# A change to a kernel

A Trainium2 kernel in raw Bass. Each change is traced through the code before it is run; then its result is given, and at the end why.

## The inputs

From the reference program:

~~~python
kernel_name = 'mk_gnn_preln_d1_gnn_r64_dbebd1'
_drawn_inputs = setup_inputs
def setup_inputs(seed: int=0):
    np.random.seed(seed)
    _w = jnp.asarray
    def _rec_inputs():
        import jax
        import jax.numpy as jnp
        _gk = jax.random.key(seed)
        x = -8.776e-05 + 1 * jax.random.normal(jax.random.fold_in(_gk, 1), (50000, 512), jnp.float32)
        src = jax.random.randint(jax.random.fold_in(_gk, 2), (12500,), 0, 50000, jnp.int32)
        dst = jnp.minimum((50000 * jax.random.uniform(jax.random.fold_in(_gk, 3), (12500,)) ** 2.0).astype(jnp.int32), 49999)
        _o = jnp.argsort(dst, stable=True)
        src = src[_o]
        dst = dst[_o]
        return (x, src, dst)
    x, src, dst = _rec_inputs()
    def _L0_gnn_setup():
        import jax, jax.numpy as jnp
        import numpy as np
        N_NODES = 10000
        N_EDGES = 2500
        D_FEAT = 512
        OUT_CH = 512
        key = jax.random.key(seed)
        k1, k2, k3, k4 = jax.random.split(key, 4)
        x = jax.random.normal(k1, (N_NODES, D_FEAT), dtype=jnp.float32)
        edge_index = jax.random.randint(k2, (N_EDGES, 2), 0, N_NODES, dtype=jnp.int64)
        W = jax.random.normal(k3, (OUT_CH, 2 * D_FEAT), dtype=jnp.float32) / np.sqrt(2 * D_FEAT)
        b = jax.random.normal(k4, (OUT_CH,), dtype=jnp.float32) * 0.01
        return {'x': x, 'edge_index': edge_index, 'num_local_nodes': N_NODES, 'W': W, 'b': b}
    _L0_gnn_all = _L0_gnn_setup()
    _L0_gnn_in = {k: v for k, v in _L0_gnn_all.items() if k in ('W', 'b')}
    del _L0_gnn_all
    return {'x': x, 'src': src, 'dst': dst, 'L0_gnn_W': _L0_gnn_in['W'], 'L0_gnn_b': _L0_gnn_in['b']}
def setup_inputs(seed=0):
    import zlib
    import numpy as np
    out = dict(_drawn_inputs(seed))
    spreads = {}
    factors = {'L0_gnn_b': 8.0}
    for name, (base, spread) in spreads.items():
        noise = np.random.default_rng([zlib.crc32(name.encode()), seed]).standard_normal(out[name].shape)
        drawn = base * np.exp(spread * noise) if base else spread * noise
        out[name] = jnp.asarray(drawn.astype(out[name].dtype))
    for name, factor in factors.items():
        out[name] = (out[name] * factor).astype(out[name].dtype)
    return out
~~~

## The kernel

This version passes the check below. Parts that the changes do not touch are left out, as marked.

~~~python
import concourse.bass as bass
from concourse import mybir
from contextlib import ExitStack
def gnn_message_passing_kernel(
    nc: bass.Bass,
    x: bass.AP,
    node_cols: bass.AP,
    src_rows: bass.AP,
    w_chunks: bass.AP,
    bias: bass.AP,
    out: bass.AP,
):
    F32 = mybir.dt.float32
    F32R = mybir.dt.float32r
    I32 = mybir.dt.int32
    ALU = mybir.AluOpType
    ACT = mybir.ActivationFunctionType
    P = 128
    N, D = x.shape
    TILES = node_cols.shape[1] // 2
    OUT = bias.shape[1]
    SIDES = 2
    KD = D // P
    K = SIDES * KD
    EPS = 1e-5
    TRIPLES = 12
    FIRST3 = TILES - 2 - 3 * TRIPLES
    GROUPS = ([(f, 2) for f in range(0, FIRST3, 2)] + [(f, 3) for f in range(FIRST3, TILES - 2, 3)]
              + [(TILES - 2, 2)])
    W_LOADS = 4
    W_FIRST = 2
    W_POOL = 5
    XS = 8
    RAMP = 4
    RING = 52
    FIRST_ADD = 56
    ROWS = 4
    LANES = 32
    COPY_RUNS = 16
    COPY_ROWS = COPY_RUNS * 25
    COPIES = N // COPY_ROWS
    COPY_SLOTS = 5
    COPY_AHEAD = 3
    SMALL_ROUNDS = 2
    SMALL_PIECE = 5 * D * 4
# ... lines 46 to 48 left out
    with ctx:
        def sb(name, shape, dt):
            return ctx.enter_context(nc.sbuf_tensor(name, shape, dt))
        def ps(name, shape):
            return ctx.enter_context(nc.psum_tensor(name, shape, F32))
        def sem(name):
            return ctx.enter_context(nc.semaphore(name))
        w_hi = sb("w_hi", [P, K, OUT], F32R)
        w_lo = sb("w_lo", [P, K, OUT], F32R)
        bias_bc = sb("bias_bc", [P, OUT], F32)
# ... lines 59 to 65 left out
        eps = sb("eps", [P, 1], F32)
        warm = sb("warm", [P, 1], F32)
        add_i = sb("add_i", [P, TILES], I32)
        xg = sb("xg", [P, XS, SIDES, D], F32)
        stats = sb("stats", [P, 2, SIDES, 6], F32)
        mean_var = sb("mean_var", [P, 2, SIDES, 2], F32)
        std = sb("std", [P, 2, SIDES], F32)
        rough = sb("rough", [P, 2, SIDES], F32)
        newton = sb("newton", [P, 2, 3, SIDES], F32)
        rstd = sb("rstd", [P, 2, SIDES], F32)
        neg_mean = sb("neg_mean", [P, 2, SIDES], F32)
        ht_hi = sb("ht_hi", [P, 2, SIDES, KD * P], F32R)
        ht_lo = sb("ht_lo", [P, 2, SIDES, KD * P], F32R)
        row_lanes = sb("row_lanes", [P, ROWS, 2 * P], I32)
        src_row = sb("src_row", [P, 3 * P], I32)
# ... lines 81 to 84 left out
        zb = sb("zb", [P, OUT], F32)
        m_hi = sb("m_hi", [P, 3, OUT], F32R)
        m_lo = sb("m_lo", [P, 3, OUT], F32R)
        ring = sb("ring", [P, RING, OUT], F32)
        ht_ps = [[ps(f"ht_ps{b}{s}", [P, KD * P]) for s in range(SIDES)] for b in range(2)]
        z_ps = [ps(f"z_ps{b}", [P, OUT]) for b in range(2)]
        agg_ps = [ps(f"agg_ps{b}", [P, OUT]) for b in range(2)]
        nodes_loaded = sem("nodes_loaded")
        w_loaded = [sem(f"w_loaded{n}") for n in range(W_LOADS)]
# ... lines 94 to 98 left out
        x_arrived = [sem(f"x_arrived{b}") for b in range(XS)]
        first_arrived = [sem(f"first_arrived{s}") for s in range(SIDES)]
        first_mean = sem("first_mean")
        first_std = sem("first_std")
        first_rstd = sem("first_rstd")
        lanes_made = sem("lanes_made")
        row_arrived = [sem(f"row_arrived{b}") for b in range(ROWS)]
        row_spread = sem("row_spread")
        scattered = sem("scattered")
        src_cast = sem("src_cast")
        w_hi_ready = sem("w_hi_ready")
# ... lines 110 to 112 left out
        var_ready = sem("var_ready")
        std_ready = sem("std_ready")
        rstd_done = sem("rstd_done")
        mean_ready = sem("mean_ready")
        centred = sem("centred")
        h_ready = sem("h_ready")
        transposed = sem("transposed")
        hi_ready = sem("hi_ready")
        lo_ready = sem("lo_ready")
        mm_done = sem("mm_done")
        biased = sem("biased")
        mhi_ready = sem("mhi_ready")
        mlo_ready = sem("mlo_ready")
        same_ready = sem("same_ready")
        counted = sem("counted")
# ... lines 128 to 132 left out
        def place(t, b):
            if not isinstance(t, int) or t < FIRST3:
                return b, t - b, 2
            if t >= TILES - 2:
                return 1 - b, t - b, 2
            pos = (t - FIRST3) % 3
            return pos, t - pos, 3
        def sums_before(t, b):
            pos, first, size = place(t, b)
            if isinstance(t, int) and first == 0:
                return 0
            last = place(first - 1, 1)[2] if isinstance(t, int) else 2
            return first - last + min(pos + 1, last)
        block = ctx.enter_context(nc.Block(no_gpsimd_drain=True))
        @block.sync
        def _(sp):
            sp.dma_start(node_i[:, :], node_cols).then_inc(nodes_loaded, 16)
            w_of = w_chunks.rearrange("p (k o) -> p k o", o=OUT)
            for n in range(W_LOADS):
# ... lines 152 to 155 left out
                sp.dma_start(ring[:, ks, :], w_of[:, ks, :]).then_inc(w_loaded[n], 16)
            sp.dma_start(bias_bc[:, :], bias.to_broadcast([P, OUT])).then_inc(bias_loaded, 16)
            out_runs = out[0:N, :].rearrange("(c a b) d -> c a (b d)", a=COPY_RUNS, c=COPIES)
            x_runs = x.rearrange("(c a b) d -> c a (b d)", a=COPY_RUNS, c=COPIES)
            rounds = COPIES // COPY_SLOTS
            def copy(n, j, piece=None):
                if j >= COPY_AHEAD:
                    sp.wait_ge(copied[j - COPY_AHEAD], 16 * (n + 1))
                elif not (isinstance(n, int) and n == 0):
                    sp.wait_ge(copied[j - COPY_AHEAD + COPY_SLOTS], 16 * n)
                sp.dma_start(out_runs[COPY_SLOTS * n + j], x_runs[COPY_SLOTS * n + j], max_dma_last_dim=piece
                             ).then_inc(copied[j], 16)
# ... lines 168 to 177 left out
        def _(pool):
            def gather_side(t, s):
                b = t % XS
                if s == 0 and t >= RAMP:
                    pool.wait_ge(transposed, SIDES * (max(t - XS, (t - RAMP + 1) // 2) + 1))
                if t == 0 and s == 0:
                    pool.wait_ge(nodes_loaded, 16)
                column = s * TILES + t
                nc.gpsimd.indirect_dma_start(
                    out=xg[:, b, s, :], out_offset=None, in_=x,
                    in_offset=bass.IndirectOffsetOnAxis(ap=node_i[:, column:column + 1], axis=0),
                    bounds_check=last_node, oob_is_err=False
                ).then_inc(first_arrived[s] if t == 0 else x_arrived[b], 16)
            def add(group):
                first, size = GROUPS[group]
                if group == 0:
                    for j in range(COPY_SLOTS):
                        pool.wait_ge(copied[j], 16 * (COPIES // COPY_SLOTS))
                else:
                    pool.wait_ge(scattered, 16 * first)
                if group < len(GROUPS) - 1:
                    pool.wait_ge(add_ready, first + size)
                for t in range(first, first + size):
                    if group == len(GROUPS) - 1:
# ... lines 202 to 206 left out
                    nc.gpsimd.indirect_dma_start(
                        out=out, out_offset=bass.IndirectOffsetOnAxis(ap=add_i[:, t:t + 1], axis=0),
                        in_=ring[:, t % RING, :], in_offset=None, bounds_check=last_row,
                        compute_op=ALU.add).then_inc(scattered, 16)
            nc.gpsimd.memset(row_lanes[:, :, :], 0).then_inc(lanes_made, 1)
            last_node = pool.to_reg(N - 1)
            last_row = pool.to_reg(N + 3 * P - 1)
            nc.gpsimd.iota(spare_i[:, :], pattern=[[P, 3]], base=N, channel_multiplier=1).then_inc(spare_made, 1)
            nc.gpsimd.memset(eps[:, :], EPS).then_inc(eps_made, 1)
            pool.wait_ge(consts, 2)
            nc.gpsimd.affine_select(out=identity[:, :], in_=identity[:, :], compare_op=ALU.not_equal, fill=1.0,
# ... lines 218 to 221 left out
            for t in range(FIRST_ADD):
                if t == RAMP:
                    for k in range(W_POOL, K):
                        pool.wait_ge(w_hi_ready, k + 1)
                        nc.gpsimd.tensor_tensor(w_lo[:, k, :], ring[:, k, :], w_hi[:, k, :].bitcast(F32),
                                                ALU.subtract).then_inc(w_rest_ready, 1)
# ... lines 228 to 240 left out
        def _(dve):
            def statistics(t, m):
                b = m % 2
                dve.wait_ge(x_arrived[m], 4 * (t - m) + (0 if m == 0 else 32))
                for s in range(SIDES):
                    nc.vector.bn_stats(stats[:, b, s, :], xg[:, m, s, :]).then_inc(stats_done, 1)
            def aggregate(t, b):
                if isinstance(t, int):
                    dve.wait_ge(stats_done, SIDES * (t + 1))
                for s in range(SIDES):
                    nc.vector.bn_aggr(mean_var[:, b, s, :], stats[:, b, s, :]).then_inc(var_ready, 1)
                dve.wait_ge(var_ready, SIDES * (t + 1))
                nc.vector.tensor_scalar(neg_mean[:, b, :], mean_var[:, b, :, 0], -1.0, None, ALU.mult
                                        ).then_inc(mean_ready, 1)
            def scales(t, b):
                dve.wait_ge(std_ready, t + 1)
                nc.vector.reciprocal(rough[:, b, :], std[:, b, :]).then_inc(rstd_done, 1)
                dve.wait_ge(rstd_done, 5 * t + 1)
                nc.vector.scalar_tensor_tensor(out=newton[:, b, 0, :], in0=mean_var[:, b, :, 1], scalar=EPS,
                                               in1=rough[:, b, :], op0=ALU.add, op1=ALU.mult
                                               ).then_inc(rstd_done, 1)
                dve.wait_ge(rstd_done, 5 * t + 2)
                nc.vector.tensor_tensor(newton[:, b, 1, :], newton[:, b, 0, :], rough[:, b, :], ALU.mult
                                        ).then_inc(rstd_done, 1)
                dve.wait_ge(rstd_done, 5 * t + 3)
                nc.vector.tensor_scalar(newton[:, b, 2, :], newton[:, b, 1, :], -0.5, 1.5, ALU.mult, ALU.add
                                        ).then_inc(rstd_done, 1)
                dve.wait_ge(rstd_done, 5 * t + 4)
                nc.vector.tensor_tensor(rstd[:, b, :], newton[:, b, 2, :], rough[:, b, :], ALU.mult
                                        ).then_inc(rstd_done, 1)
            def low_parts(t, b):
                for s in range(SIDES):
                    dve.wait_ge(hi_ready, SIDES * t + s + 1)
                    nc.vector.tensor_tensor(ht_lo[:, b, s, :], ht_ps[b][s][:, :], ht_hi[:, b, s, :].bitcast(F32),
                                            ALU.subtract).then_inc(lo_ready, 1)
            def add_bias(t, b):
                dve.wait_ge(mm_done, t + 1)
                if not isinstance(t, int):
                    dve.wait_ge(stats_done, SIDES * (t + 4))
                nc.vector.tensor_tensor(zb[:, :], z_ps[b][:, :], bias_bc[:, :], ALU.add).then_inc(biased, 1)
            def same_source(t, m):
                b = m % 2
                pos, first, size = place(t, b)
                if size == 3:
                    if b == 0 or pos == 0:
                        dve.wait_ge(row_arrived[m // 2], 2 * (t - m) + 16)
                    nc.vector.stream_shuffle(src_row[:, pos * P:(pos + 1) * P], row_lanes[:, m // 2, b * P:(b + 1) * P],
                                             [0] * LANES).then_inc(row_spread, 1)
                    dve.wait_ge(row_spread, t + 1)
                elif isinstance(t, int) and t == TILES - 2:
                    dve.wait_ge(row_arrived[m // 2], 2 * (t - m) + 16)
                    for half in range(2):
                        nc.vector.stream_shuffle(src_row[:, half * P:(half + 1) * P],
                                                 row_lanes[:, m // 2, (1 - half) * P:(2 - half) * P], [0] * LANES
                                                 ).then_inc(row_spread, 1)
                    dve.wait_ge(row_spread, t + 2)
                elif b == 0:
                    dve.wait_ge(row_arrived[m // 2], 2 * (t - m) + 16)
                    nc.vector.stream_shuffle(src_row[:, 0:2 * P], row_lanes[:, m // 2, :], [0] * LANES
                                             ).then_inc(row_spread, 2)
                    dve.wait_ge(row_spread, t + 2)
                if not (isinstance(t, int) and t < 2):
                    dve.wait_ge(agg_done, sums_before(t, b))
                width = (pos + 1) * P
                block = pos * (pos + 1) // 2
                row = src_row[:, 0:width]
                mine = src_f[:, bass.ds(t, 1)]
                nc.vector.tensor_scalar(same[:, block:block + pos + 1, :].rearrange("p a j -> p (a j)"), row, mine,
                                        None, ALU.is_equal).then_inc(same_ready, 1)
                nc.vector.scalar_tensor_tensor(out=found[:, 0:width], in0=row, scalar=mine,
                                               in1=earlier[:, 3 * P - width:], op0=ALU.is_equal, op1=ALU.mult,
                                               accum_out=count[:, b:b + 1]).then_inc(counted, 1)
            def lanes(t, b):
                dve.wait_ge(counted, t + 1)
                nc.vector.scalar_tensor_tensor(out=move[:, b:b + 1], in0=count[:, b:b + 1], scalar=0.5,
                                               in1=to_spare[:, bass.ds(t, 1)], op0=ALU.is_gt, op1=ALU.mult
                                               ).then_inc(moved, 1)
                dve.wait_ge(moved, t + 1)
                nc.vector.tensor_tensor(add_i[:, bass.ds(t, 1)], move[:, b:b + 1], src_f[:, bass.ds(t, 1)],
                                        ALU.add).then_inc(add_ready, 1)
            def message_low(t, b):
                pos = place(t, b)[0]
                dve.wait_ge(mhi_ready, t + 1)
                nc.vector.scalar_tensor_tensor(out=m_lo[:, pos, :], in0=zb[:, :], scalar=0.0,
                                               in1=m_hi[:, pos, :].bitcast(F32), op0=ALU.max, op1=ALU.subtract
                                               ).then_inc(mlo_ready, 1)
            def step(s, m):
                b = m % 2
                def has(d):
                    return not isinstance(s, int) or 0 <= s + d < TILES
                if has(2):
                    statistics(s + 2, (m + 2) % XS)
                if has(-1):
                    add_bias(s - 1, 1 - b)
                if has(2):
                    aggregate(s + 2, b)
                if has(-1):
                    same_source(s - 1, (m - 1) % XS)
                if isinstance(s, int) and s == 0:
                    low_parts(1, 1)
                if has(2):
                    scales(s + 2, b)
                if has(1) and not (isinstance(s, int) and s == 0):
                    low_parts(s + 1, 1 - b)
                if has(-1):
                    message_low(s - 1, 1 - b)
                    lanes(s - 1, 1 - b)
            nc.vector.memset(identity[:, :], 0.0).then_inc(consts, 1)
            nc.vector.memset(earlier[:, :], 1.0).then_inc(consts, 1)
            dve.wait_ge(nodes_loaded, 16)
            dve.wait_ge(spare_made, 1)
# ... lines 352 to 354 left out
            for b in range(2):
                nc.vector.scalar_tensor_tensor(out=to_spare[:, b:FIRST3:2], in0=src_f[:, b:FIRST3:2], scalar=-1.0,
                                               in1=spare_f[:, b:b + 1].to_broadcast([P, FIRST3 // 2]),
                                               op0=ALU.mult, op1=ALU.add).then_inc(src_cast, 1)
            for b in range(3):
                nc.vector.scalar_tensor_tensor(out=to_spare[:, FIRST3 + b:TILES - 2:3],
                                               in0=src_f[:, FIRST3 + b:TILES - 2:3], scalar=-1.0,
                                               in1=spare_f[:, b:b + 1].to_broadcast([P, TRIPLES]),
                                               op0=ALU.mult, op1=ALU.add).then_inc(src_cast, 1)
            nc.vector.scalar_tensor_tensor(out=to_spare[:, TILES - 2:], in0=src_f[:, TILES - 2:], scalar=-1.0,
                                           in1=spare_f[:, 0:2], op0=ALU.mult, op1=ALU.add).then_inc(src_cast, 1)
            def w_low_parts(first, end):
                for k in range(first, end):
                    dve.wait_ge(w_hi_ready, k + 1)
                    nc.vector.tensor_tensor(w_lo[:, k, :], ring[:, k, :], w_hi[:, k, :].bitcast(F32),
                                            ALU.subtract).then_inc(w_lo_ready, 1)
            def first_moments(s, mean_sem):
                dve.wait_ge(first_arrived[s], 16)
                nc.vector.bn_stats(stats[:, 0, s, :], xg[:, 0, s, :]).then_inc(stats_done, 1)
                dve.wait_ge(stats_done, s + 1)
                nc.vector.bn_aggr(mean_var[:, 0, s, :], stats[:, 0, s, :]).then_inc(var_ready, 1)
                dve.wait_ge(var_ready, s + 1)
                nc.vector.tensor_scalar(neg_mean[:, 0, s:s + 1], mean_var[:, 0, s, 0:1], -1.0, None, ALU.mult
                                        ).then_inc(mean_sem, 1)
            def first_scale(s, std_sem, rstd_sem):
                near = rough[:, 0, s:s + 1]
                dve.wait_ge(std_sem, 1)
                nc.vector.reciprocal(near, std[:, 0, s:s + 1]).then_inc(rstd_sem, 1)
                dve.wait_ge(rstd_sem, 1)
                nc.vector.scalar_tensor_tensor(out=newton[:, 0, 0, s:s + 1], in0=mean_var[:, 0, s, 1:2], scalar=EPS,
                                               in1=near, op0=ALU.add, op1=ALU.mult).then_inc(rstd_sem, 1)
                dve.wait_ge(rstd_sem, 2)
                nc.vector.tensor_tensor(newton[:, 0, 1, s:s + 1], newton[:, 0, 0, s:s + 1], near, ALU.mult
                                        ).then_inc(rstd_sem, 1)
                dve.wait_ge(rstd_sem, 3)
                nc.vector.tensor_scalar(newton[:, 0, 2, s:s + 1], newton[:, 0, 1, s:s + 1], -0.5, 1.5, ALU.mult,
                                        ALU.add).then_inc(rstd_sem, 1)
                dve.wait_ge(rstd_sem, 4)
                nc.vector.tensor_tensor(rstd[:, 0, s:s + 1], newton[:, 0, 2, s:s + 1], near, ALU.mult
                                        ).then_inc(rstd_sem, 1)
            def first_low_part(s):
                dve.wait_ge(hi_ready, s + 1)
                nc.vector.tensor_tensor(ht_lo[:, 0, s, :], ht_ps[0][s][:, :], ht_hi[:, 0, s, :].bitcast(F32),
                                        ALU.subtract).then_inc(lo_ready, 1)
            w_low_parts(0, W_FIRST)
            first_moments(0, first_mean)
            first_scale(0, first_std, first_rstd)
            first_moments(1, mean_ready)
            first_scale(1, std_ready, rstd_done)
            first_low_part(0)
            w_low_parts(W_FIRST, KD)
            first_low_part(1)
            statistics(1, 1)
            aggregate(1, 1)
            w_low_parts(KD, W_POOL)
            scales(1, 1)
            dve.wait_ge(bias_loaded, 16)
            dve.wait_ge(consts, 4)
            dve.wait_ge(src_cast, 8)
# ... lines 414 to 424 left out
        def _(act):
            def load_row(t, slot):
                act.dma_start(row_lanes[0::LANES, slot, :],
                              src_rows[0:1, bass.ds(t * P, 2 * P)].to_broadcast([P // LANES, 2 * P])
                              ).then_inc(row_arrived[slot], 16)
            def w_high_parts(first, end):
                for k in range(first, end):
                    if k % (K // W_LOADS) == 0:
                        act.wait_ge(w_loaded[k // (K // W_LOADS)], 16)
                    nc.scalar.copy(w_hi[:, k, :], ring[:, k, :]).then_inc(w_hi_ready, 1)
            def high_parts(t, b):
                for s in range(SIDES):
                    act.wait_ge(transposed, SIDES * t + s + 1)
                    if s == 0 and not (isinstance(t, int) and t < 2):
                        act.wait_ge(mm_done, t - 1)
                    nc.scalar.copy(ht_hi[:, b, s, :], ht_ps[b][s][:, :]).then_inc(hi_ready, 1)
            def centre(t, m):
                b = m % 2
                act.wait_ge(mean_ready, t + 1)
                for s in range(SIDES):
                    nc.scalar.activation(xg[:, m, s, :], xg[:, m, s, :], ACT.Relu, bias=neg_mean[:, b, s:s + 1]
                                         ).then_inc(centred, 1)
            def divide(t, m):
                b = m % 2
                act.wait_ge(rstd_done, 5 * (t + 1))
                for s in range(SIDES):
                    act.wait_ge(centred, SIDES * t + s + 1)
                    nc.scalar.activation(xg[:, m, s, :], xg[:, m, s, :], ACT.Copy, scale=rstd[:, b, s:s + 1]
                                         ).then_inc(h_ready, 1)
            def deviation(t, b):
                act.wait_ge(var_ready, SIDES * (t + 1))
                nc.scalar.activation(std[:, b, :], mean_var[:, b, :, 1], ACT.Sqrt, bias=eps[:, :]
                                     ).then_inc(std_ready, 1)
            def message_high(t, b):
                act.wait_ge(biased, t + 1)
                if not (isinstance(t, int) and t < 2):
                    act.wait_ge(agg_done, sums_before(t, b))
                nc.scalar.activation(m_hi[:, place(t, b)[0], :], zb[:, :], ACT.Relu).then_inc(mhi_ready, 1)
            def store_sum(t, bank, again):
                act.wait_ge(agg_done, t + 1)
                slot = t - RING if again else t
                nc.scalar.copy(ring[:, bass.ds(slot, 1), :].rearrange("p a o -> p (a o)"), agg_ps[bank][:, :]
                               ).then_inc(ring_filled, 1)
            def store_pair(t, again):
                if again:
                    act.wait_ge(scattered, 16 * (t - RING) + 32)
                for b in range(2):
                    store_sum(t + b, b, again)
            def step(s, m, again=False):
                b = m % 2
                def has(d):
                    return not isinstance(s, int) or 0 <= s + d < TILES
                triple = isinstance(s, int) and FIRST3 <= s - 4 < TILES - 2 and (s - 4 - FIRST3) % 3 == 0
                if triple:
                    act.wait_ge(scattered, 16 * (s - 1 - RING))
                    store_sum(s - 4, 0, True)
                    store_sum(s - 3, 1, True)
                    if s == TILES - 1:
                        store_sum(s - 2, 0, True)
                if has(1):
                    high_parts(s + 1, 1 - b)
                if has(-1):
                    message_high(s - 1, 1 - b)
                if has(2):
                    deviation(s + 2, b)
                    centre(s + 2, (m + 2) % XS)
                if triple and s < TILES - 1:
                    store_sum(s - 2, 0, True)
                if b and has(-3) and place(s - 3, 0)[2] == 2:
                    store_pair(s - 3, again)
                if b and has(-3) and has(2 * ROWS - 2):
                    act.wait_ge(counted, s - 1)
                    load_row(s + 2 * ROWS - 3, (m - 3) % XS // 2)
                if has(2):
                    divide(s + 2, (m + 2) % XS)
            act.wait_ge(lanes_made, 1)
            for pair in range(ROWS):
                load_row(2 * pair, pair)
            act.wait_ge(eps_made, 1)
            nc.scalar.activation(warm[:, :], eps[:, :], ACT.Sqrt)
            w_high_parts(0, W_FIRST)
            def first_centre(s, mean_sem, std_sem):
                act.wait_ge(var_ready, s + 1)
                nc.scalar.activation(std[:, 0, s:s + 1], mean_var[:, 0, s, 1:2], ACT.Sqrt, bias=eps[:, :]
                                     ).then_inc(std_sem, 1)
                act.wait_ge(mean_sem, 1)
                nc.scalar.activation(xg[:, 0, s, :], xg[:, 0, s, :], ACT.Relu, bias=neg_mean[:, 0, s:s + 1]
                                     ).then_inc(centred, 1)
            def first_divide(s, rstd_sem):
                act.wait_ge(rstd_sem, 5)
                act.wait_ge(centred, s + 1)
                nc.scalar.activation(xg[:, 0, s, :], xg[:, 0, s, :], ACT.Copy, scale=rstd[:, 0, s:s + 1]
                                     ).then_inc(h_ready, 1)
            def first_high_part(s):
                act.wait_ge(transposed, s + 1)
                nc.scalar.copy(ht_hi[:, 0, s, :], ht_ps[0][s][:, :]).then_inc(hi_ready, 1)
            first_centre(0, first_mean, first_std)
            first_divide(0, first_rstd)
            first_centre(1, mean_ready, std_ready)
            first_high_part(0)
            first_divide(1, rstd_done)
            w_high_parts(W_FIRST, KD)
            first_high_part(1)
            w_high_parts(KD, K)
            deviation(1, 1)
            centre(1, 1)
            divide(1, 1)
            for s in range(0, 3):
                step(s, s)
            with act.Fori(3, RING - XS, XS) as s:
                for d in range(XS):
                    step(s + d, (3 + d) % XS)
# ... lines 537 to 543 left out
            for s in range(RING + 3 + XS * rounds, TILES):
                step(s, s % XS, again=True)
            act.wait_ge(scattered, 16 * (TILES - RING))
            store_sum(TILES - 2, 1, True)
            step(TILES, TILES % XS, again=True)
        @block.tensor
        def _(pe):
            def transposes(t, m):
                b = m % 2
                for s in range(SIDES):
                    pe.wait_ge(h_ready, SIDES * t + s + 1)
                    if not (isinstance(t, int) and t < 2):
                        pe.wait_ge(lo_ready, SIDES * (t - 2) + s + 1)
                    for k in range(KD):
                        last = nc.tensor.transpose(ht_ps[b][s][:, k * P:(k + 1) * P],
                                                   xg[:, m, s, k * P:(k + 1) * P], identity[:, :])
                    last.then_inc(transposed, 1)
            def products(t, b, sides=(0, 1)):
                if not (isinstance(t, int) and t < 2):
                    pe.wait_ge(biased, t - 1)
                for s in sides:
                    pe.wait_ge(lo_ready, SIDES * t + s + 1)
                    for k in range(KD):
                        if isinstance(t, int) and t == 0:
                            c = s * KD + k
                            if c < W_POOL:
                                pe.wait_ge(w_lo_ready, c + 1)
                            else:
                                pe.wait_ge(w_rest_ready, c - W_POOL + 1)
                        hi = ht_hi[:, b, s, k * P:(k + 1) * P]
                        lo = ht_lo[:, b, s, k * P:(k + 1) * P]
                        c = s * KD + k
                        nc.tensor.matmul(z_ps[b][:, :], hi, w_hi[:, c, :], start=(c == 0), stop=False)
                        nc.tensor.matmul(z_ps[b][:, :], hi, w_lo[:, c, :], start=False, stop=False)
                        last = nc.tensor.matmul(z_ps[b][:, :], lo, w_hi[:, c, :], start=False, stop=(c == K - 1))
                if sides[-1] == 1:
                    last.then_inc(mm_done, 1)
            def sum_of(bank, terms):
                for n, (blk, pos) in enumerate(terms):
                    nc.tensor.matmul(agg_ps[bank][:, :], same[:, blk, :], m_hi[:, pos, :], start=(n == 0), stop=False)
                    last = nc.tensor.matmul(agg_ps[bank][:, :], same[:, blk, :], m_lo[:, pos, :], start=False,
                                            stop=(n == len(terms) - 1))
                last.then_inc(agg_done, 1)
            def sums_of_pair(t):
                pe.wait_ge(same_ready, t + 2)
                if not isinstance(t, int) or t >= 2:
                    pe.wait_ge(ring_filled, t)
                pe.wait_ge(mlo_ready, t + 2)
                sum_of(0, ((0, 0), (1, 1)))
                sum_of(1, ((2, 1),))
            def first_sums_of_triple(t):
                pe.wait_ge(same_ready, t + 3)
                pe.wait_ge(ring_filled, t)
                pe.wait_ge(mlo_ready, t + 3)
                sum_of(0, ((0, 0), (1, 1), (3, 2)))
                sum_of(1, ((2, 1), (4, 2)))
            def last_sum_of_triple(t):
                pe.wait_ge(ring_filled, t + 1)
                sum_of(0, ((5, 2),))
            def first_of_last_pair(t):
                pe.wait_ge(same_ready, t + 1)
                pe.wait_ge(ring_filled, t)
                pe.wait_ge(mlo_ready, t + 1)
                sum_of(1, ((2, 1),))
                nc.tensor.matmul(agg_ps[0][:, :], same[:, 1, :], m_hi[:, 1, :], start=True, stop=False)
                nc.tensor.matmul(agg_ps[0][:, :], same[:, 1, :], m_lo[:, 1, :], start=False, stop=False)
            def second_of_last_pair(t):
                pe.wait_ge(same_ready, t + 1)
                pe.wait_ge(mhi_ready, t + 1)
                nc.tensor.matmul(agg_ps[0][:, :], same[:, 0, :], m_hi[:, 0, :], start=False, stop=False)
                pe.wait_ge(mlo_ready, t + 1)
                nc.tensor.matmul(agg_ps[0][:, :], same[:, 0, :], m_lo[:, 0, :], start=False, stop=True
                                 ).then_inc(agg_done, 1)
            def step(s, m, pair=None, triple=None, rest=None, between=None):
                b = m % 2
                def has(d):
                    return not isinstance(s, int) or 0 <= s + d < TILES
                if has(1):
                    transposes(s + 1, (m + 1) % XS)
                if rest:
                    last_sum_of_triple(s - 4)
                if between:
                    products(s, b, (0,))
                    first_sums_of_triple(s - 3)
                    products(s, b, (1,))
                elif has(0):
                    products(s, b)
                if pair:
                    sums_of_pair(s - 2)
                if triple:
                    first_sums_of_triple(s - 3)
            pe.wait_ge(consts, 4)
            transposes(0, 0)
            products(0, 0)
            transposes(1, 1)
            products(1, 1, (0,))
            transposes(2, 2)
            products(1, 1, (1,))
            step(2, 2, pair=True)
            rounds = (FIRST3 - 2) // XS
# ... lines 644 to 657 left out
def kernel(x, src, dst, L0_gnn_W, L0_gnn_b):
# ... lines 659 to 677 left out
    args = [nc.dram_tensor(name, a.shape, mb.dt.from_np(a.dtype), kind="ExternalInput").ap()
            for name, a in arrays.items()]
    out = nc.dram_tensor("out", (n + 384, d), mb.dt.float32, kind="ExternalOutput").ap()
# ... lines 681 to 684 left out
~~~

## The check

Each version is built for the chip and then run in the instruction-level simulator with its race detector on. The run must end, and the outputs must be finite and agree with the reference within bounds. A version can fail by a data race, a semaphore race, a deadlock, NaN or inf, wrong values, a read of memory that it has not written, or a refusal by the build. The simulator fills memory that was never written with NaN and refuses most reads of bytes that still belong to an earlier tile.

## Change 1, to the kernel above

~~~diff
--- before.py
+++ after.py
@@ -28,7 +28,6 @@
     GROUPS = ([(f, 2) for f in range(0, FIRST3, 2)] + [(f, 3) for f in range(FIRST3, TILES - 2, 3)]
               + [(TILES - 2, 2)])
     W_LOADS = 4
-    W_FIRST = 2
     W_POOL = 5
     XS = 8
     RAMP = 4
@@ -71,8 +70,8 @@
         mean_var = sb("mean_var", [P, 2, SIDES, 2], F32)
         std = sb("std", [P, 2, SIDES], F32)
         rough = sb("rough", [P, 2, SIDES], F32)
-        newton = sb("newton", [P, 2, 3, SIDES], F32)
-        rstd = sb("rstd", [P, 2, SIDES], F32)
+        newton = sb("newton", [P, 3, 2, SIDES], F32)
+        rstd = sb("rstd", [P, 2, 2, SIDES], F32)
         neg_mean = sb("neg_mean", [P, 2, SIDES], F32)
         ht_hi = sb("ht_hi", [P, 2, SIDES, KD * P], F32R)
         ht_lo = sb("ht_lo", [P, 2, SIDES, KD * P], F32R)
@@ -87,7 +86,7 @@
         m_lo = sb("m_lo", [P, 3, OUT], F32R)
         ring = sb("ring", [P, RING, OUT], F32)
         ht_ps = [[ps(f"ht_ps{b}{s}", [P, KD * P]) for s in range(SIDES)] for b in range(2)]
-        z_ps = [ps(f"z_ps{b}", [P, OUT]) for b in range(2)]
+        z_ps = [ps(f"z_ps{s}", [P, OUT]) for s in range(SIDES)]
         agg_ps = [ps(f"agg_ps{b}", [P, OUT]) for b in range(2)]
         nodes_loaded = sem("nodes_loaded")
         w_loaded = [sem(f"w_loaded{n}") for n in range(W_LOADS)]
@@ -99,8 +98,6 @@
         x_arrived = [sem(f"x_arrived{b}") for b in range(XS)]
         first_arrived = [sem(f"first_arrived{s}") for s in range(SIDES)]
         first_mean = sem("first_mean")
-        first_std = sem("first_std")
-        first_rstd = sem("first_rstd")
         lanes_made = sem("lanes_made")
         row_arrived = [sem(f"row_arrived{b}") for b in range(ROWS)]
         row_spread = sem("row_spread")
@@ -114,12 +111,13 @@
         std_ready = sem("std_ready")
         rstd_done = sem("rstd_done")
         mean_ready = sem("mean_ready")
-        centred = sem("centred")
         h_ready = sem("h_ready")
         transposed = sem("transposed")
         hi_ready = sem("hi_ready")
         lo_ready = sem("lo_ready")
+        half_done = sem("half_done")
         mm_done = sem("mm_done")
+        half_scaled = sem("half_scaled")
         biased = sem("biased")
         mhi_ready = sem("mhi_ready")
         mlo_ready = sem("mlo_ready")
@@ -252,32 +250,44 @@
                 dve.wait_ge(var_ready, SIDES * (t + 1))
                 nc.vector.tensor_scalar(neg_mean[:, b, :], mean_var[:, b, :, 0], -1.0, None, ALU.mult
                                         ).then_inc(mean_ready, 1)
-            def scales(t, b):
+            def scales(t, q):
+                first = t - 1
                 dve.wait_ge(std_ready, t + 1)
-                nc.vector.reciprocal(rough[:, b, :], std[:, b, :]).then_inc(rstd_done, 1)
-                dve.wait_ge(rstd_done, 5 * t + 1)
-                nc.vector.scalar_tensor_tensor(out=newton[:, b, 0, :], in0=mean_var[:, b, :, 1], scalar=EPS,
-                                               in1=rough[:, b, :], op0=ALU.add, op1=ALU.mult
-                                               ).then_inc(rstd_done, 1)
-                dve.wait_ge(rstd_done, 5 * t + 2)
-                nc.vector.tensor_tensor(newton[:, b, 1, :], newton[:, b, 0, :], rough[:, b, :], ALU.mult
-                                        ).then_inc(rstd_done, 1)
-                dve.wait_ge(rstd_done, 5 * t + 3)
-                nc.vector.tensor_scalar(newton[:, b, 2, :], newton[:, b, 1, :], -0.5, 1.5, ALU.mult, ALU.add
-                                        ).then_inc(rstd_done, 1)
-                dve.wait_ge(rstd_done, 5 * t + 4)
-                nc.vector.tensor_tensor(rstd[:, b, :], newton[:, b, 2, :], rough[:, b, :], ALU.mult
-                                        ).then_inc(rstd_done, 1)
+                nc.vector.reciprocal(rough[:, :, :], std[:, :, :]).then_inc(rstd_done, 2)
+                dve.wait_ge(rstd_done, 5 * first + 2)
+                nc.vector.scalar_tensor_tensor(out=newton[:, 0, :, :], in0=mean_var[:, :, :, 1], scalar=EPS,
+                                               in1=rough[:, :, :], op0=ALU.add, op1=ALU.mult
+                                               ).then_inc(rstd_done, 2)
+                dve.wait_ge(rstd_done, 5 * first + 4)
+                nc.vector.tensor_tensor(newton[:, 1, :, :], newton[:, 0, :, :], rough[:, :, :], ALU.mult
+                                        ).then_inc(rstd_done, 2)
+                dve.wait_ge(rstd_done, 5 * first + 6)
+                nc.vector.tensor_scalar(newton[:, 2, :, :], newton[:, 1, :, :], -0.5, 1.5, ALU.mult, ALU.add
+                                        ).then_inc(rstd_done, 2)
+                dve.wait_ge(rstd_done, 5 * first + 8)
+                nc.vector.tensor_tensor(rstd[:, q, :, :], newton[:, 2, :, :], rough[:, :, :], ALU.mult
+                                        ).then_inc(rstd_done, 2)
             def low_parts(t, b):
                 for s in range(SIDES):
                     dve.wait_ge(hi_ready, SIDES * t + s + 1)
                     nc.vector.tensor_tensor(ht_lo[:, b, s, :], ht_ps[b][s][:, :], ht_hi[:, b, s, :].bitcast(F32),
                                             ALU.subtract).then_inc(lo_ready, 1)
-            def add_bias(t, b):
+            def first_half(t, m):
+                q, b = m // 2 % 2, m % 2
+                dve.wait_ge(rstd_done, 5 * (t - b + 2))
+                if not (isinstance(t, int) and t == 0):
+                    dve.wait_ge(mlo_ready, t)
+                dve.wait_ge(half_done, t + 1)
+                nc.vector.scalar_tensor_tensor(out=zb[:, :], in0=z_ps[0][:, :], scalar=rstd[:, q, b, 0:1],
+                                               in1=bias_bc[:, :], op0=ALU.mult, op1=ALU.add).then_inc(half_scaled, 1)
+            def second_half(t, m):
+                q, b = m // 2 % 2, m % 2
+                dve.wait_ge(half_scaled, t + 1)
                 dve.wait_ge(mm_done, t + 1)
                 if not isinstance(t, int):
                     dve.wait_ge(stats_done, SIDES * (t + 4))
-                nc.vector.tensor_tensor(zb[:, :], z_ps[b][:, :], bias_bc[:, :], ALU.add).then_inc(biased, 1)
+                nc.vector.scalar_tensor_tensor(out=zb[:, :], in0=z_ps[1][:, :], scalar=rstd[:, q, b, 1:2],
+                                               in1=zb[:, :], op0=ALU.mult, op1=ALU.add).then_inc(biased, 1)
             def same_source(t, m):
                 b = m % 2
                 pos, first, size = place(t, b)
@@ -331,20 +341,20 @@
                 if has(2):
                     statistics(s + 2, (m + 2) % XS)
                 if has(-1):
-                    add_bias(s - 1, 1 - b)
+                    second_half(s - 1, (m - 1) % XS)
                 if has(2):
                     aggregate(s + 2, b)
                 if has(-1):
                     same_source(s - 1, (m - 1) % XS)
-                if isinstance(s, int) and s == 0:
-                    low_parts(1, 1)
-                if has(2):
-                    scales(s + 2, b)
-                if has(1) and not (isinstance(s, int) and s == 0):
+                if has(1):
                     low_parts(s + 1, 1 - b)
                 if has(-1):
                     message_low(s - 1, 1 - b)
                     lanes(s - 1, 1 - b)
+                if has(0):
+                    first_half(s, m)
+                if b == 1 and has(2):
+                    scales(s + 2, (m + 1) % XS // 2 % 2)
             nc.vector.memset(identity[:, :], 0.0).then_inc(consts, 1)
             nc.vector.memset(earlier[:, :], 1.0).then_inc(consts, 1)
             dve.wait_ge(nodes_loaded, 16)
@@ -376,38 +386,21 @@
                 dve.wait_ge(var_ready, s + 1)
                 nc.vector.tensor_scalar(neg_mean[:, 0, s:s + 1], mean_var[:, 0, s, 0:1], -1.0, None, ALU.mult
                                         ).then_inc(mean_sem, 1)
-            def first_scale(s, std_sem, rstd_sem):
-                near = rough[:, 0, s:s + 1]
-                dve.wait_ge(std_sem, 1)
-                nc.vector.reciprocal(near, std[:, 0, s:s + 1]).then_inc(rstd_sem, 1)
-                dve.wait_ge(rstd_sem, 1)
-                nc.vector.scalar_tensor_tensor(out=newton[:, 0, 0, s:s + 1], in0=mean_var[:, 0, s, 1:2], scalar=EPS,
-                                               in1=near, op0=ALU.add, op1=ALU.mult).then_inc(rstd_sem, 1)
-                dve.wait_ge(rstd_sem, 2)
-                nc.vector.tensor_tensor(newton[:, 0, 1, s:s + 1], newton[:, 0, 0, s:s + 1], near, ALU.mult
-                                        ).then_inc(rstd_sem, 1)
-                dve.wait_ge(rstd_sem, 3)
-                nc.vector.tensor_scalar(newton[:, 0, 2, s:s + 1], newton[:, 0, 1, s:s + 1], -0.5, 1.5, ALU.mult,
-                                        ALU.add).then_inc(rstd_sem, 1)
-                dve.wait_ge(rstd_sem, 4)
-                nc.vector.tensor_tensor(rstd[:, 0, s:s + 1], newton[:, 0, 2, s:s + 1], near, ALU.mult
-                                        ).then_inc(rstd_sem, 1)
             def first_low_part(s):
                 dve.wait_ge(hi_ready, s + 1)
                 nc.vector.tensor_tensor(ht_lo[:, 0, s, :], ht_ps[0][s][:, :], ht_hi[:, 0, s, :].bitcast(F32),
                                         ALU.subtract).then_inc(lo_ready, 1)
-            w_low_parts(0, W_FIRST)
             first_moments(0, first_mean)
-            first_scale(0, first_std, first_rstd)
             first_moments(1, mean_ready)
-            first_scale(1, std_ready, rstd_done)
+            w_low_parts(0, 2)
             first_low_part(0)
-            w_low_parts(W_FIRST, KD)
+            w_low_parts(2, 3)
             first_low_part(1)
+            w_low_parts(3, KD)
             statistics(1, 1)
             aggregate(1, 1)
             w_low_parts(KD, W_POOL)
-            scales(1, 1)
+            scales(1, 0)
             dve.wait_ge(bias_loaded, 16)
             dve.wait_ge(consts, 4)
             dve.wait_ge(src_cast, 8)
@@ -443,18 +436,11 @@
                 act.wait_ge(mean_ready, t + 1)
                 for s in range(SIDES):
                     nc.scalar.activation(xg[:, m, s, :], xg[:, m, s, :], ACT.Relu, bias=neg_mean[:, b, s:s + 1]
-                                         ).then_inc(centred, 1)
-            def divide(t, m):
-                b = m % 2
-                act.wait_ge(rstd_done, 5 * (t + 1))
-                for s in range(SIDES):
-                    act.wait_ge(centred, SIDES * t + s + 1)
-                    nc.scalar.activation(xg[:, m, s, :], xg[:, m, s, :], ACT.Copy, scale=rstd[:, b, s:s + 1]
                                          ).then_inc(h_ready, 1)
-            def deviation(t, b):
+            def deviations(t):
                 act.wait_ge(var_ready, SIDES * (t + 1))
-                nc.scalar.activation(std[:, b, :], mean_var[:, b, :, 1], ACT.Sqrt, bias=eps[:, :]
-                                     ).then_inc(std_ready, 1)
+                nc.scalar.activation(std[:, :, :], mean_var[:, :, :, 1], ACT.Sqrt, bias=eps[:, :]
+                                     ).then_inc(std_ready, 2)
             def message_high(t, b):
                 act.wait_ge(biased, t + 1)
                 if not (isinstance(t, int) and t < 2):
@@ -486,7 +472,8 @@
                 if has(-1):
                     message_high(s - 1, 1 - b)
                 if has(2):
-                    deviation(s + 2, b)
+                    if b == 1:
+                        deviations(s + 2)
                     centre(s + 2, (m + 2) % XS)
                 if triple and s < TILES - 1:
                     store_sum(s - 2, 0, True)
@@ -495,40 +482,26 @@
                 if b and has(-3) and has(2 * ROWS - 2):
                     act.wait_ge(counted, s - 1)
                     load_row(s + 2 * ROWS - 3, (m - 3) % XS // 2)
-                if has(2):
-                    divide(s + 2, (m + 2) % XS)
             act.wait_ge(lanes_made, 1)
             for pair in range(ROWS):
                 load_row(2 * pair, pair)
             act.wait_ge(eps_made, 1)
             nc.scalar.activation(warm[:, :], eps[:, :], ACT.Sqrt)
-            w_high_parts(0, W_FIRST)
-            def first_centre(s, mean_sem, std_sem):
-                act.wait_ge(var_ready, s + 1)
-                nc.scalar.activation(std[:, 0, s:s + 1], mean_var[:, 0, s, 1:2], ACT.Sqrt, bias=eps[:, :]
-                                     ).then_inc(std_sem, 1)
+            w_high_parts(0, KD)
+            def first_centre(s, mean_sem):
                 act.wait_ge(mean_sem, 1)
                 nc.scalar.activation(xg[:, 0, s, :], xg[:, 0, s, :], ACT.Relu, bias=neg_mean[:, 0, s:s + 1]
-                                     ).then_inc(centred, 1)
-            def first_divide(s, rstd_sem):
-                act.wait_ge(rstd_sem, 5)
-                act.wait_ge(centred, s + 1)
-                nc.scalar.activation(xg[:, 0, s, :], xg[:, 0, s, :], ACT.Copy, scale=rstd[:, 0, s:s + 1]
                                      ).then_inc(h_ready, 1)
             def first_high_part(s):
                 act.wait_ge(transposed, s + 1)
                 nc.scalar.copy(ht_hi[:, 0, s, :], ht_ps[0][s][:, :]).then_inc(hi_ready, 1)
-            first_centre(0, first_mean, first_std)
-            first_divide(0, first_rstd)
-            first_centre(1, mean_ready, std_ready)
+            first_centre(0, first_mean)
+            first_centre(1, mean_ready)
             first_high_part(0)
-            first_divide(1, rstd_done)
-            w_high_parts(W_FIRST, KD)
             first_high_part(1)
             w_high_parts(KD, K)
-            deviation(1, 1)
+            deviations(1)
             centre(1, 1)
-            divide(1, 1)
             for s in range(0, 3):
                 step(s, s)
             with act.Fori(3, RING - XS, XS) as s:
@@ -559,25 +532,27 @@
                                                    xg[:, m, s, k * P:(k + 1) * P], identity[:, :])
                     last.then_inc(transposed, 1)
             def products(t, b, sides=(0, 1)):
-                if not (isinstance(t, int) and t < 2):
-                    pe.wait_ge(biased, t - 1)
                 for s in sides:
-                    pe.wait_ge(lo_ready, SIDES * t + s + 1)
+                    if not (isinstance(t, int) and t == 0):
+                        pe.wait_ge(half_scaled if s == 0 else biased, t)
+                    pe.wait_ge(hi_ready, SIDES * t + s + 1)
                     for k in range(KD):
+                        c = s * KD + k
+                        hi = ht_hi[:, b, s, k * P:(k + 1) * P]
+                        lo = ht_lo[:, b, s, k * P:(k + 1) * P]
                         if isinstance(t, int) and t == 0:
-                            c = s * KD + k
+                            pe.wait_ge(w_hi_ready, c + 1)
+                        nc.tensor.matmul(z_ps[s][:, :], hi, w_hi[:, c, :], start=(k == 0), stop=False)
+                        if isinstance(t, int) and t == 0:
                             if c < W_POOL:
                                 pe.wait_ge(w_lo_ready, c + 1)
                             else:
                                 pe.wait_ge(w_rest_ready, c - W_POOL + 1)
-                        hi = ht_hi[:, b, s, k * P:(k + 1) * P]
-                        lo = ht_lo[:, b, s, k * P:(k + 1) * P]
-                        c = s * KD + k
-                        nc.tensor.matmul(z_ps[b][:, :], hi, w_hi[:, c, :], start=(c == 0), stop=False)
-                        nc.tensor.matmul(z_ps[b][:, :], hi, w_lo[:, c, :], start=False, stop=False)
-                        last = nc.tensor.matmul(z_ps[b][:, :], lo, w_hi[:, c, :], start=False, stop=(c == K - 1))
-                if sides[-1] == 1:
-                    last.then_inc(mm_done, 1)
+                        nc.tensor.matmul(z_ps[s][:, :], hi, w_lo[:, c, :], start=False, stop=False)
+                        if k == 0:
+                            pe.wait_ge(lo_ready, SIDES * t + s + 1)
+                        last = nc.tensor.matmul(z_ps[s][:, :], lo, w_hi[:, c, :], start=False, stop=(k == KD - 1))
+                    last.then_inc(half_done if s == 0 else mm_done, 1)
             def sum_of(bank, terms):
                 for n, (blk, pos) in enumerate(terms):
                     nc.tensor.matmul(agg_ps[bank][:, :], same[:, blk, :], m_hi[:, pos, :], start=(n == 0), stop=False)
@@ -634,8 +609,9 @@
                     first_sums_of_triple(s - 3)
             pe.wait_ge(consts, 4)
             transposes(0, 0)
-            products(0, 0)
+            products(0, 0, (0,))
             transposes(1, 1)
+            products(0, 0, (1,))
             products(1, 1, (0,))
             transposes(2, 2)
             products(1, 1, (1,))
~~~

### Trace

1. Hunks in order.
- `W_FIRST` goes.
- `newton` becomes [P,3,2,SIDES]; `rstd` becomes [P,2,2,SIDES], with a pair slot q.
- `z_ps` is indexed by side, not tile parity.
- Semaphores `first_std`, `first_rstd`, `centred` go; `half_done`, `half_scaled` come.
- `scales` runs once per tile pair, each increment 2.
- `add_bias` splits into `first_half` and `second_half`, both writing `zb`.
- DVE `step` is reordered, and its prologue loses `first_scale`.
- ACT: `divide` goes, `centre` increments `h_ready`, `deviations` covers a pair.
- PE: `products` waits per side and increments `half_done` or `mm_done`; the prologue is reordered.

2. Algebra. Could dropping the scale before the matmul change values? `rstd` is positive, so relu((x-mean)·rstd) = rstd·relu(x-mean). Rows of `z_ps` are edges (`hi` is [d, edge], used as lhsT), and `rstd[:, q, b, s:s+1]` is per edge. Each side has its own bank and factor: z0·r0 + bias, then z1·r1 + zb. The result is equal up to rounding.

3. Counts of `scales`. 12500 edges in 128-row tiles give TILES = 98 and FIRST3 = 60. `scales(1, 0)`: `wait_ge(std_ready, 2)` is met by `deviations(1)` adding 2. Waits are 2, 4, 6, 8, and the total is 10. `first_half(0)` and `first_half(1)` wait 5·2 = 10. `scales(3)` at s=1: first=2, waits 12 to 18, ends at 20; `first_half(2)` wants 20. Last: s=95, t=97 ends at 490; `first_half(96)` and `(97)` want 490. `std_ready` is 98 and so is the wait. Closed.

4. Slot q. Writer: `(m + 1) % XS // 2 % 2`; reader: `m // 2 % 2`. For s=7, m=7 the writer gives 0; tile 8 has m=0 and reads 0. For s=1 the writer gives 1; tile 2 reads 1. Is a slot overwritten too early? `scales` at step s rewrites the slot of tiles s-3 and s-2; `second_half(s-2)` ran in step s-1, and message work in that step waited for `biased` through ACT. Closed.

5. `mean_var` and `std`. `deviations(s+2)` reads both parities: parity 0 from `aggregate(s+1)`, parity 1 from `aggregate(s+2)`, covered by `wait_ge(var_ready, SIDES*(t+1))`. At t=1 all four columns are written, by `first_moments` twice and `aggregate(1, 1)`. The next writer is `aggregate(s+3)`, in DVE step s+1, behind `scales`, which waited `std_ready` (ACT's read finished) and then `rstd_done` past its own read. Rewriting `std` needs the old reciprocal finished: `first_half(s-1)` waited the full `rstd_done` before `aggregate(s+2)` raised `var_ready`. `rough` and `newton` are covered by the same wait.

6. `neg_mean`: formerly `divide` and `centred` stood nearby. Does `aggregate(t+2)` at step t overwrite before `centre(t)` reads? Before it in that step `second_half(t-1)` waits `mm_done` ≥ t. PE issues `transposes(t)`, which waits `h_ready` 2t+2, before side 1 of `products(t-1)`. For t=1 the prologue holds: `transposes(1, 1)` precedes `products(0, 0, (1,))`. For t=0, `first_low_part(1)` waits `hi_ready` 2, which follows both centres. Closed.

7. `zb`, a single buffer. `first_half(t)` writes it; the old readers are `message_high(t-1)` and `message_low(t-1)`. `wait_ge(mlo_ready, t)` covers the second, and that one waited `mhi_ready`, so it covers the first too. `second_half` reads `zb` behind `wait_ge(half_scaled, t + 1)`; the Trainium skill's VectorE page says a semaphore removes the stale same-engine read-after-write, and this is one. Its consumers wait `biased`.

8. PSUM. `z_ps[0]` is rewritten by `products(t)` after `half_scaled` ≥ t, meaning `first_half(t-1)` has read it; `z_ps[1]` after `biased` ≥ t. The reads wait `half_done` and `mm_done`, attached to the last matmul of each side. `start=(k == 0)` opens one group per bank, and each bank has 512 fp32. Four `ht_ps`, two `z_ps` and two `agg_ps` make eight banks. Each new DVE operation has one PSUM tensor input, within the limit the PSUM page of the Trainium skill gives.

9. `ht_hi` and `ht_lo`. Matmul hi waits `hi_ready`; lo waits `lo_ready` at k=0 before its first use. `w_hi` and `w_lo` at tile 0 wait `w_hi_ready` c+1 and `w_lo_ready` or `w_rest_ready`. Reuse: `high_parts(t)` waits `mm_done` ≥ t-1, so `products(t-2)` has finished both sides; `low_parts(t)` follows `hi_ready`.

10. Startup, for a cycle. ACT: `w_hi` 0..3, both centres, first high parts, `w_hi` 4..7, `deviations(1)`, `centre(1)`. DVE: both moments, `w_lo` 0..1, low 0, `w_lo` 2, low 1, `w_lo` 3, tile 1 statistics, `w_lo` 4, `scales(1)`. PE side 0 gets all its inputs. `transposes(1)` needs `centre(1)`, which needs `mean_ready` 2 and nothing from later PE work. Side 1 needs pool's c=5..7, issued before gather 4. `products(1,(0,))` needs `half_scaled` 1: DVE step 0 passes `low_parts(1)` through ACT step 0, then `first_half(0)`. `transposes(2)` needs `centre(2)`, in ACT step 0. `products(1,(1,))` needs `biased` 1, from DVE step 1, with `mm_done` 1 already set.

11. Steady state. DVE step s: `second_half(s-1)` needs PE step s-1; `low_parts(s+1)` needs the transposes opening PE step s; `first_half(s)` needs `half_done` s+1, and PE side 0 needs `first_half(s-1)`. `scales(s+2)` needs ACT step s, behind `message_high(s-1)`, already released. With `between`, the first sums of the triple of tiles s-3..s-1 sit after side 0 and want `mlo_ready` s, from `message_low(s-1)` earlier in DVE step s than `first_half(s)`. `sums_of_pair` sits after both sides with the same need. No cycle appears.

12. Tail. DVE step 97 issues `first_half(97)` after `message_low(96)`; step 98 does `second_half(97)`, with no `first_half` since `has(0)` is false. Tile 97 needs no further `first_half` or `second_half`. The PE calls for the last pair and some loop lines are left out; both helpers wait on signals from earlier DVE work.

13. `xg`. Only `centre` now writes it in place, after `mean_ready`, and the gather into a slot still waits `transposed`. Each new or changed semaphore has one incrementing engine: `half_done` PE, `half_scaled` DVE, `h_ready` ACT. The new access patterns, such as `mean_var[:, :, :, 1]`, step partitions only in dim 0.

14. Weighing. No fault found. The riskiest access is `first_half` writing the single `zb` one tile early, closed by `dve.wait_ge(mlo_ready, t)`; next is `neg_mean`, closed by PE order behind `mm_done`. A pass is forecast, with residual doubt in the left-out loop lines.

Verdict before the run: it passes the check (chance of passing: 88 in 100).

### Result

The version passed the check.

## Why change 1 passed

A near version failed with a data race:

~~~text
RaceCondition: Single-core race (core 0)
WRITE(zb) without proper synchronization with prior op READ(zb) which is DVE instruction #53, but this WRITE is only synchronized with DVE instructions through #48.
Prior Instruction I-837 : DVE TensorScalarPtr wait:S[mhi_ready]>=1 out=[dt.float32r@m_lo_set:[[1536, 128], [1, 512]]] in=[dt.float32@zb_set:[[512, 128], [1, 512]], 0, dt.float32@m_hi_set:[[1536, 128], [1, 512]]] op0=AluOpType.max reverse0=False op1=AluOpType.subtract reverse1=False apply_transpose=False is_tensor_scalar_addr=False is_scalar_tensor_tensor=True is_tensor_tensor_scan=False negate_second_output=False  update:S[mlo_ready]++1
[cut]
~~~

From that version to this one:

~~~diff
--- before.py
+++ after.py
@@ -276,4 +276,6 @@
                 q, b = m // 2 % 2, m % 2
                 dve.wait_ge(rstd_done, 5 * (t - b + 2))
+                if not (isinstance(t, int) and t == 0):
+                    dve.wait_ge(mlo_ready, t)
                 dve.wait_ge(half_done, t + 1)
                 nc.vector.scalar_tensor_tensor(out=zb[:, :], in0=z_ps[0][:, :], scalar=rstd[:, q, b, 0:1],
@@ -349,8 +351,7 @@
                 if has(-1):
                     message_low(s - 1, 1 - b)
+                    lanes(s - 1, 1 - b)
                 if has(0):
                     first_half(s, m)
-                if has(-1):
-                    lanes(s - 1, 1 - b)
                 if b == 1 and has(2):
                     scales(s + 2, (m + 1) % XS // 2 % 2)
~~~

`zb` is one buffer, and the change moves its first write forward. The old `add_bias(t)` wrote it in step t+1. The new `first_half(t)` writes it in step t, after `message_low(s - 1, 1 - b)` has read it; in the near version nothing stands between the two.

What orders the two is `dve.wait_ge(mlo_ready, t)`: `message_low(t-1)` raises `mlo_ready` to t when its read ends.

The near version lacked that wait and ran `lanes` after `first_half`. Its message names the prior read: the instruction waiting `S[mhi_ready]>=1` and updating `S[mlo_ready]++1`, which is `message_low(0)`, DVE #53. The write was synchronized only through #48. The excerpt does not print the writing instruction; in the order of the DVE code it is `first_half(1)`, the next write of `zb` after `message_low(0)`.

The deciding rule comes from the message: queue order on DVE does not count as synchronization between a read by one DVE instruction and a write by a later one. The Trainium skill's VectorE page measures a stale read-after-write, not this write-after-read, so the chip's behaviour in the near version is not shown here.

In the kernel before the change, `lanes` followed `message_low` and contained `dve.wait_ge(moved, t + 1)`, a wait on a later DVE instruction, before the next `add_bias`. This version has that order again and the explicit wait as well.

The trace in hindsight. The forecast was right. Step 7 decided it: `wait_ge(mlo_ready, t)` covers `message_low(t-1)`, and through `mhi_ready` also `message_high(t-1)`. Step 14 named the same access as the riskiest, which the near run confirms.

Step 13 is false in "only `centre` now writes it in place": `first_centre` also writes `xg[:, 0, s, :]` in place for tile 0; its ordering holds through `first_mean` or `mean_ready` and `h_ready`.

The values 60, 10, 20 and 490 recount correctly. TILES = 98 in step 3 rests on host code left out. Step 12 is incomplete where it says that both helpers wait on signals from earlier DVE work: they also wait on `ring_filled` and `mhi_ready`, which ACT raises. Step 12 and the loop calls behind step 11 rest on left-out lines; the pass settles that doubt for the simulator only.

To carry over. When a step is reordered so that a single-buffer write follows its last reader on the same engine, check that a wait on that reader's own semaphore or on a later compute instruction of that engine, directly or through another engine that had waited for it, or an explicit drain, stands between them.
